# A change to a kernel

A Trainium2 kernel in raw Bass. Each change is traced through the code before it is run; then its result is given, and at the end why.

## The inputs

The reference program's inputs, by name, type and shape:

~~~text
x: float32 [16, 256, 256]
ctx_1024: float32 [16, 77, 256]
L0_xattn_Wq: float32 [256, 256]
L0_xattn_bq: float32 [256]
L0_xattn_Wkv: float32 [256, 512]
L0_xattn_bkv: float32 [512]
L0_xattn_Wp: float32 [256, 256]
L0_xattn_bp: float32 [256]
L0_ffn_ln_g: float32 [256]
L0_ffn_ln_b: float32 [256]
L0_ffn_router_w: float32 [256, 8]
L0_ffn_eg: float32 [8, 256]
L0_ffn_eb: float32 [8, 256]
L0_ffn_W1: float32 [8, 256, 1024]
L0_ffn_b1: float32 [8, 1024]
L0_ffn_W2: float32 [8, 256, 1024]
L0_ffn_b2: float32 [8, 1024]
L0_ffn_Wo: float32 [8, 1024, 256]
L0_ffn_bo: float32 [8, 256]
~~~

## The kernel

This version passes the check below. Parts that the changes do not touch are left out, as marked.

~~~python
from contextlib import ExitStack
import numpy as np
import concourse.bass as bass
from concourse import mybir
from concourse.alu_op_type import AluOpType as ALU
F32 = mybir.dt.float32
F32R = mybir.dt.float32r
BF16 = mybir.dt.bfloat16
I32 = mybir.dt.int32
U32 = mybir.dt.uint32
ACTF = mybir.ActivationFunctionType
AXX = mybir.AxisListType.X
P = 128
BATCH, SEQ, D = 16, 256, 256
CTX = 77
HEADS, HD = 16, 16
EXPERTS, HIDDEN = 8, 1024
EPS = 1e-5
CLIP_OUT = 10000.0
CLIP_GATE = 20.0
TOKENS = BATCH * SEQ
NT = TOKENS // P
DC = D // P
HC = HIDDEN // P
HPC = HEADS // DC
KEYS = HEADS * CTX
KB = -(-KEYS // P)
TAIL = KEYS - (KB - 1) * P
BLOCK_HEADS = 3
VW = HD + 1
TILE = 512
SUBS = TILE // P
MAX_TILES = (2 * TOKENS + EXPERTS * (TILE - 1)) // TILE
SLOT_BLOCKS = MAX_TILES * SUBS
ROWS = TOKENS + P
C_IDENT = 0
C_TRI = C_IDENT + P
C_IOTA = C_TRI + P
C_KMASK = C_IOTA + P
C_VMASK = C_KMASK + HPC
C_TOKEN = C_VMASK + KB * BLOCK_HEADS
C_DUMP = C_TOKEN + NT
C_THR = C_DUMP + 1
NTHR = -(-TOKENS // TILE)
C_END = C_THR + NTHR
X_G, X_B, X_B1, X_B2 = 0, DC, 2 * DC, 2 * DC + HC
X_END = 2 * DC + 2 * HC
def block_heads(i):
    first = i * P // CTX
    last = min(i * P + P - 1, KEYS - 1) // CTX
    return first, last - first + 1
# ... lines 52 to 67 left out
    def __init__(self, sem):
        self.sem, self.count, self.items, self.reached = sem, 0, [], {}
    def do(self, fn):
        self.items.append(fn)
    def sig(self, fn):
        self.count += 1
        self.items.append(lambda e: fn(e).then_inc(self.sem, 1))
        return self.sem, self.count
    def wait(self, *tokens):
        for sem, value in tokens:
            if self.reached.get(id(sem), 0) < value:
                self.reached[id(sem)] = value
                self.items.append(lambda e, sem=sem, value=value: e.wait_ge(sem, value))
    def then(self, fn):
        token = self.sig(fn)
        self.wait(token)
        return token
    def dma(self, flow, out, in_):
        flow.count += 16
        self.items.append(lambda e: e.dma_start(out, in_).then_inc(flow.sem, 16))
        return flow.sem, flow.count
    def emit(self, engine):
        for item in self.items:
            item(engine)
class Flow:
    def __init__(self, sem):
        self.sem, self.count = sem, 0
    @property
    def token(self):
        return self.sem, self.count
def build(nc, a, out):
    ctx = ExitStack()
    scope = [ctx]
    def sb(name, shape, dt=F32):
        return scope[-1].enter_context(nc.sbuf_tensor(name, shape, dt))
    def sem(name):
        return ctx.enter_context(nc.semaphore(name))
    def flow(name):
        return Flow(sem(name))
    PR = 4
    with ctx:
        z_rows = nc.dram_tensor("z_rows", [ROWS, D], F32, kind="Internal").ap()
        v_flat = nc.dram_tensor("v_flat", [BATCH, KEYS, VW], F32, kind="Internal").ap()
# ... lines 111 to 124 left out
        banks = [ctx.enter_context(nc.psum_tensor(f"bank{i}", [P, 512], F32)) for i in range(8)]
# ... lines 126 to 140 left out
        for i, n in enumerate(("bv", "bp", "ln_g", "ln_b")):
            sp.dma(f_const, rows[:, i, :], a[n].broadcast_to([P, D]))
        t_const = f_const.token
        XR, XBR, XFR = 8, 8, 4
# ... lines 145 to 178 left out
        def take(kind, free, queue):
            n = turn[kind] % len(free)
            turn[kind] += 1
            if free[n]:
                queue.wait(free[n])
            return n
        t = {}
        SCALE = 1.0 / float(np.sqrt(HD))
        bq_scaled = sb("bq_scaled", [P, DC])
        dve.wait(t_const)
        t_bq = dve.sig(lambda e: e.tensor_scalar(bq_scaled[:, :], qk_bias[:, 0:DC], SCALE, None,
                                                 ALU.mult))
        t_half = pool.sig(lambda e: e.memset(half[:, :], -0.5))
        t_zero = pool.sig(lambda e: e.memset(zeros[:, :], 0.0))
        t_ones = [pool.sig(lambda e, i=i: e.memset(v_sb[i][:, :, HD:VW], 1.0)) for i in range(2)]
        def load_x(i):
            if i >= XR:
                sp.wait(t["xb", i - XR], t["xn", i - XR])
            t["x", i] = sp.dma(f_x[i % XR], xs[i % XR][:, :], a["x"][i * P:(i + 1) * P, :])
        def load_ctx(b):
            if b >= 2:
                sp.wait(t["ctx_t", b - 2])
            t["ctx", b] = sp.dma(f_ctx[b % 2], cs[b % 2][:, :], a["ctx"][b * CTX:(b + 1) * CTX, :])
        def rsqrt_on_pool(dst, src):
            pool.then(lambda e: e.tensor_scalar(dst, src, EPS, None, ALU.add))
            return pool.then(lambda e: e.tensor_tensor(dst, dst, half[:, :], ALU.pow))
        def norm_stats(which, i, src):
            st = stats[:, which, i, :]
            mv = small[:, i, 4 * which:4 * which + 2]
            dve.then(lambda e: e.bn_stats(st, src))
            return dve.sig(lambda e: e.bn_aggr(mv, st))
        def keys_values(b):
# ... lines 211 to 221 left out
            tok = act.sig(lambda e: e.activation(c_t[:, :, :], ps[:, 0:DC * CTX].rearrange(
                "p (c k) -> p c k", c=DC), ACTF.Copy))
            misc_free[n] = tok
            n = take("misc", misc_free, pe)
# ... lines 226 to 241 left out
            for m in range(DC):
                tok = act.sig(lambda e, m=m: e.activation(
                    k_t[:, m, :], psk[:, m * CTX:(m + 1) * CTX], ACTF.Identity,
                    bias=qk_bias[:, DC + m:DC + m + 1]))
            misc_free[n] = tok
# ... lines 247 to 249 left out
            for m in range(DC):
                tok = pool.sig(lambda e, m=m: e.tensor_tensor(
                    k_blocks[b % 2][:, m, :, :],
                    k_t[:, m, :].unsqueeze(1).broadcast_to([P, HPC, CTX]),
                    const[:, C_KMASK:C_KMASK + HPC].unsqueeze(2).broadcast_to([P, HPC, CTX]),
                    ALU.mult))
            t["k_blocks", b] = tok
            dve.wait(tv, t_const, t_ones[1])
            if b >= 2:
                dve.wait(t["v_store", b - 2])
            tok = dve.sig(lambda e: e.tensor_tensor(
                v_sb[b % 2][:, :, 0:HD],
                psv[0:CTX, 0:D].rearrange("k (h d) -> k h d", h=HEADS),
                bv_row[0:CTX, :].rearrange("k (h d) -> k h d", h=HEADS), ALU.add))
            misc_free[nv] = tok
            sp.wait(tok)
# ... lines 266 to 268 left out
        def load_values(b):
            sp.wait(t["v_store", b])
            if b >= 2:
                sp.wait(t["v_blocks", b - 2])
            full = (KB - 1) * P
            sp.dma(f_vload[b % 2], v_rep[b % 2][:, 0:KB - 1, :],
                   v_flat[b][0:full, :].rearrange("(i p) d -> p i d", p=P))
            t["v_load", b] = sp.dma(f_vload[b % 2], v_rep[b % 2][0:TAIL, KB - 1, :],
                                    v_flat[b][full:KEYS, :])
        def spread_values(b):
# ... lines 279 to 283 left out
            for j in range(BLOCK_HEADS):
                for parts, lo, hi in ((P, 0, KB - 1), (TAIL, KB - 1, KB)):
                    tok = pool.sig(lambda e, j=j, parts=parts, lo=lo, hi=hi: e.tensor_tensor(
                        v_blocks[b % 2][0:parts, lo:hi, j, :], v_rep[b % 2][0:parts, lo:hi, :],
                        vm[0:parts, lo:hi, j:j + 1].broadcast_to([parts, hi - lo, VW]),
                        ALU.mult))
            t["v_blocks", b] = tok
        def x_stats(i):
            dve.wait(t["x", i])
            tok = norm_stats(0, i, xs[i % XR][:, :])
            pool.wait(tok, t_half)
            sm = small[:, i, :]
            t["x_stats", i] = rsqrt_on_pool(sm[:, 2:3], sm[:, 1:2])
        def x_norm(i):
            src, sm = xs[i % XR], small[:, i, :]
            dve.wait(t["x_stats", i])
            if i >= 2:
                dve.wait(t["xn_t", i - 2])
            t["xn", i] = dve.sig(lambda e: e.tensor_scalar(
                xn[i % 2][:, :], src[:, :], sm[:, 0:1], sm[:, 2:3], ALU.subtract, ALU.mult))
            pool.wait(t_const)
            if i >= XBR:
                pool.wait(t["x1", i - XBR])
            t["xb", i] = pool.sig(lambda e: e.tensor_tensor(
                xb[i % XBR][:, :], src[:, :], bp_row, ALU.add))
        def transpose_xn(i):
            b, s = divmod(i, 2)
# ... lines 311 to 320 left out
            tok = act.sig(lambda e: e.activation(
                xn_t[b % 2][:, :, s * P:(s + 1) * P],
                ps[:, 0:DC * P].rearrange("p (c k) -> p c k", c=DC), ACTF.Copy))
            misc_free[n] = tok
            t["xn_t_sb", i] = tok
        def queries(b):
# ... lines 327 to 338 left out
            for m in range(DC):
                tok = act.sig(lambda e, m=m: e.activation(
                    q_t[b % 2][:, m, :], ps[:, m * SEQ:(m + 1) * SEQ], ACTF.Identity,
                    bias=bq_scaled[:, m:m + 1], scale=SCALE))
            misc_free[n] = tok
            t["q", b] = tok
        HPB = HPC // 2
        def scores(i, u):
# ... lines 347 to 359 left out
            dve.wait(tok)
            if u == 0 and i >= 2:
                dve.wait(t["probs_t", i - 2])
            dve.then(lambda e: e.tensor_reduce(mx, view, AXX, ALU.max))
            tok = dve.sig(lambda e: e.tensor_tensor(
                probs[i % 2][:, h0:h0 + HPB, :], view,
                mx.unsqueeze(2).broadcast_to([P, HPB, CTX]), ALU.subtract))
            score_free[n] = tok
            if g == 1:
                act.wait(tok)
                part = probs[i % 2][:, m * HPC:(m + 1) * HPC, :]
                t["probs", i, m] = act.sig(lambda e: e.activation(part, part, ACTF.Exp))
        def transpose_probs(i, g):
            n = take("trans", trans_free, pe)
# ... lines 374 to 386 left out
            whole = [k for k in blocks if k < KB - 1]
            pieces = [(P, 0, len(whole))] + ([(TAIL, len(whole), len(blocks))]
                                             if len(whole) < len(blocks) else [])
            for parts, lo, hi in pieces:
                dst = probs_t[i % 2][0:parts, blocks[0] + lo:blocks[0] + hi, :]
                src = ps[0:parts, lo * P:hi * P].rearrange("p (j k) -> p j k", k=P)
                if queue is act:
                    tok = act.sig(lambda e, dst=dst, src=src: e.activation(dst, src, ACTF.Copy))
                else:
                    tok = dve.sig(lambda e, dst=dst, src=src: e.tensor_copy(dst, src))
            trans_free[n] = tok
            t["probs_t_sb", i, g] = tok
        def values(i):
            nonlocal value_free
            b = i // 2
            if value_free:
                pe.wait(value_free)
            pe.wait(t["v_blocks", b])
            for k in range(KB):
                if k % 4 == 0:
                    pe.wait(t["probs_t_sb", i, k // 4])
                first, nh = block_heads(k)
                size = P if k < KB - 1 else TAIL
                tok = pe.sig(lambda e, k=k, first=first, nh=nh, size=size: e.matmul(
                    value_bank[:, first * VW:(first + nh) * VW],
                    probs_t[i % 2][0:size, k, :],
                    v_blocks[b % 2][0:size, k, 0:nh, :].rearrange("p j d -> p (j d)"),
                    start=(k == 0), stop=(k == KB - 1), skip_group_check=True))
            t["values", i] = tok
            dve.wait(tok)
            view = value_bank[:, 0:HEADS * VW].rearrange("p (h d) -> p h d", h=HEADS)
            dve.then(lambda e: e.reciprocal(recip[i % 2][:, :].unsqueeze(2), view[:, :, HD:VW]))
            if i >= 2:
                dve.wait(t["attn_t", i - 2])
            tok = dve.sig(lambda e: e.tensor_tensor(
                attn[i % 2][:, :].rearrange("p (h d) -> p h d", h=HEADS), view[:, :, 0:HD],
                recip[i % 2][:, :].unsqueeze(2).broadcast_to([P, HEADS, HD]), ALU.mult))
            value_free = tok
            t["attn", i] = tok
        def transposed_tile(i, src, src_token, dst, dst_readers, name):
# ... lines 427 to 434 left out
            tok = act.sig(lambda e: e.activation(
                dst[:, :, :], ps[:, 0:DC * P].rearrange("p (c k) -> p c k", c=DC), ACTF.Copy))
            misc_free[n] = tok
            return tok
        def transpose_attn(i):
            t["attn_t_sb", i] = transposed_tile(
                i, attn[i % 2], t["attn", i], attn_t[i % 2],
                [t["proj", i - 2]] if i >= 2 else [], "attn_t")
        def project(i):
# ... lines 444 to 454 left out
            tok = dve.sig(lambda e: e.tensor_tensor(x1[i % 3][:, :], ps[:, 0:D], xb[i % XBR][:, :],
                                                    ALU.add))
            misc_free[n] = tok
            t["x1", i] = tok
# ... lines 459 to 465 left out
            rsqrt_on_pool(r1, sm[:, 5:6])
            pool.then(lambda e: e.tensor_tensor(r2, r1, r1, ALU.mult))
            pool.then(lambda e: e.tensor_tensor(r2, r2, sm[:, 5:6], ALU.mult))
            rsqrt_on_pool(r2, r2)
            t["x1_stats", i] = pool.sig(lambda e: e.tensor_tensor(sm[:, 6:7], r1, r2, ALU.mult))
        def x1_norm(i):
            sm = small[:, i, :]
# ... lines 473 to 475 left out
            tok = dve.sig(lambda e: e.tensor_scalar(y[i % 2][:, :], x1[i % 3][:, :], sm[:, 4:5],
                                                    sm[:, 6:7], ALU.subtract, ALU.mult))
            pool.wait(tok)
            if i >= XFR:
                pool.wait(t["xf_t", i - XFR], t["z", i - XFR])
            pool.then(lambda e: e.tensor_tensor(xf[i % XFR][:, :], y[i % 2][:, :], g_row,
                                                ALU.mult))
            t["xf", i] = pool.sig(lambda e: e.tensor_tensor(xf[i % XFR][:, :],
                                                            xf[i % XFR][:, :], b_row, ALU.add))
        def xf_stats(i):
            dve.wait(t["xf", i])
            tok = norm_stats(2, i, xf[i % XFR][:, :])
            sm = small[:, i, :]
            pool.wait(tok)
            t["xf_stats", i] = rsqrt_on_pool(sm[:, 10:11], sm[:, 9:10])
        def finish_norm(i):
            sm = small[:, i, :]
            dve.wait(t["xf_stats", i])
            if i >= 3:
                dve.wait(t["z_store", i - 3])
            tok = dve.sig(lambda e: e.tensor_scalar(z[i % 3][:, :], xf[i % XFR][:, :], sm[:, 8:9],
                                                    sm[:, 10:11], ALU.subtract, ALU.mult))
            t["z", i] = tok
            sp.wait(tok)
            t["z_store", i] = sp.dma(f_z[i % 3], z_rows[i * P:(i + 1) * P, :], z[i % 3][:, :])
        def transpose_xf(i):
            t["xf_t_sb", i] = transposed_tile(
                i, xf[i % XFR], t["xf", i], xf_t[i % 2],
                [t["logits_mm", i - 2]] if i >= 2 else [], "xf_t")
        def route_logits(i):
# ... lines 506 to 513 left out
            act.wait(tok)
            tok = act.sig(lambda e: e.activation(logits[:, i, :], ps[:, 0:EXPERTS], ACTF.Copy))
            misc_free[n] = tok
            t["logits", i] = tok
        def best_experts(i):
            dve.wait(t["logits", i])
            dve.then(lambda e: e.max(best[:, i, :], logits[:, i, :]))
            t["best", i] = dve.sig(lambda e: e.max_index(best_idx[:, i, :], best[:, i, :],
                                                         logits[:, i, :]))
        for i in range(XR):
            load_x(i)
        load_ctx(0)
        for dst, n in ((wk, "wk"), (wv, "wv"), (wq, "wq"), (wp, "wp"), (router, "router")):
            sp.dma(f_weights, dst[:, :, :], a[n].rearrange("(c p) n -> p c n", p=P))
        t_weights = f_weights.token
        load_ctx(1)
        sp.wait(t_zero)
        sp.dma(f_dump, z_rows[TOKENS:ROWS, :], zeros[:, :])
        sp.dma(f_dump, out[TOKENS:ROWS, :], zeros[:, :])
        def step(fn, tile, *more):
            if 0 <= tile < NT:
                fn(tile, *more)
        for i in range(-5, NT + 6):
            even = i % 2 == 0
            nb = i // 2 + 1
            if i + 7 >= XR:
                step(load_x, i + 7)
            step(scores, i, 0)
            step(scores, i, 1)
            step(transpose_probs, i - 1, 0)
            step(scores, i, 2)
            step(transpose_attn, i - 2)
            step(transpose_probs, i - 1, 1)
            step(scores, i, 3)
            step(x1_norm, i - 3)
            step(transpose_probs, i - 1, 2)
            step(project, i - 2)
            if not even and 0 <= nb < BATCH:
                queries(nb)
            step(xf_stats, i - 4)
            step(finish_norm, i - 5)
            step(x_stats, i + 5)
            step(transpose_xn, i + 3)
            step(x_norm, i + 4)
            step(values, i - 1)
            if even and 0 <= nb < BATCH:
                keys_values(nb)
                if nb + 2 < BATCH:
                    load_ctx(nb + 2)
            step(transpose_xf, i - 4)
            if not even and 0 <= nb < BATCH:
                load_values(nb)
                spread_values(nb)
            step(route_logits, i - 5)
            step(best_experts, i - 6)
        scope.pop().close()
        stage1_stores = [t[n, i] for n in ("x1_store", "z_store") for i in range(NT - 3, NT)]
        pick = sb("pick", [P, 2, NT])
        gates = sb("gates", [P, 2, NT])
        gate_sum = sb("gate_sum", [P, NT])
        chosen = sb("chosen", [P, 2, NT, EXPERTS])
        both = sb("both", [P, NT, EXPERTS], BF16)
        tri = sb("tri", [P, P], BF16)
        ones = sb("ones", [P, P], BF16)
        totals = sb("totals", [P, NT, EXPERTS])
        running = sb("running", [P, EXPERTS, NT])
        zero8 = sb("zero8", [P, NT])
        place = sb("place", [P, NT, EXPERTS])
        over = sb("over", [P, EXPERTS, NTHR])
        n_tiles = sb("n_tiles", [P, EXPERTS])
        tile_end = sb("tile_end", [P, EXPERTS])
        tile_start = sb("tile_start", [P, EXPERTS])
        base = sb("base", [P, EXPERTS])
        begun = sb("begun", [1, MAX_TILES, EXPERTS])
        tile_expert_f = sb("tile_expert_f", [1, MAX_TILES])
        tile_expert = sb("tile_expert", [1, MAX_TILES], I32)
        slot = sb("slot", [P, 2, NT])
        slot_i = sb("slot_i", [P, 2, NT], I32)
        hi_lo_i = sb("hi_lo_i", [P, 2, 2, NT], I32)
        hi_lo = sb("hi_lo", [P, 2, 2, NT])
        filled = sb("filled", [P, 2, SLOT_BLOCKS])
        dump = sb("dump", [P, SLOT_BLOCKS])
        row_of = sb("row_of", [P, SLOT_BLOCKS], I32)
        iota = const[:, C_IOTA:C_IOTA + P]
        dve.wait(t_const)
        dve.sig(lambda e: e.tensor_copy(tri[:, :], const[:, C_TRI:C_TRI + P]))
        dve.sig(lambda e: e.memset(ones[:, :], 1.0))
        dve.sig(lambda e: e.memset(zero8[:, :], 0.0))
        dve.wait(t["best", NT - 1])
        tok2 = dve.then(lambda e: e.tensor_tensor(gates[:, 1, :], best[:, :, 1], best[:, :, 0],
                                                  ALU.subtract))
        act.wait(tok2)
        tok2 = act.sig(lambda e: e.activation(gates[:, 1, :], gates[:, 1, :], ACTF.Exp))
        dve.then(lambda e: e.tensor_copy(pick[:, :, :], best_idx[:, :, 0:2].rearrange(
            "p t k -> p k t")))
        for k in range(2):
            tok = dve.sig(lambda e, k=k: e.tensor_tensor(
                chosen[:, k, :, :], pick[:, k, :].unsqueeze(2).broadcast_to([P, NT, EXPERTS]),
                iota[:, 0:EXPERTS].unsqueeze(1).broadcast_to([P, NT, EXPERTS]), ALU.is_equal))
        dve.wait(tok)
        tok = dve.sig(lambda e: e.tensor_tensor(both[:, :, :], chosen[:, 0, :, :],
                                                chosen[:, 1, :, :], ALU.add))
        pe.wait(tok)
        pe.wait(*[f for f in score_free if f])
        flat_both = both[:, :, :].rearrange("p t e -> p (t e)")
        nte = NT * EXPERTS
        tok_pre = pe.sig(lambda e: e.matmul(banks[0][:, 0:nte], tri[:, :], flat_both, start=True,
                                            stop=True))
        tok_tot = pe.sig(lambda e: e.matmul(banks[1][:, 0:nte], ones[:, :], flat_both, start=True,
                                            stop=True))
        dve.wait(tok2)
        dve.then(lambda e: e.tensor_scalar(gate_sum[:, :], gates[:, 1, :], 1.0, None, ALU.add))
        dve.then(lambda e: e.reciprocal(gates[:, 0, :], gate_sum[:, :]))
        t_gates = dve.sig(lambda e: e.tensor_tensor(gates[:, 1, :], gates[:, 1, :],
                                                    gates[:, 0, :], ALU.mult))
        dve.wait(tok_tot)
        dve.then(lambda e: e.tensor_copy(totals[:, :, :], banks[1][:, 0:nte].rearrange(
            "p (t e) -> p t e", t=NT)))
        for x in range(EXPERTS):
            tok = dve.sig(lambda e, x=x: e.tensor_tensor_scan(
                running[:, x, :], totals[:, :, x], zero8[:, :], 0.0, ALU.add, ALU.add))
        dve.wait(tok)
        dve.then(lambda e: e.tensor_tensor(
            over[:, :, :], running[:, :, NT - 1:NT].broadcast_to([P, EXPERTS, NTHR]),
            const[:, C_THR:C_THR + NTHR].unsqueeze(1).broadcast_to([P, EXPERTS, NTHR]),
            ALU.is_gt))
        dve.then(lambda e: e.tensor_reduce(n_tiles[:, :], over[:, :, :], AXX, ALU.add))
        dve.then(lambda e: e.tensor_tensor_scan(tile_end[:, :], n_tiles[:, :],
                                                zero8[:, 0:EXPERTS], 0.0, ALU.add, ALU.add))
        dve.then(lambda e: e.tensor_tensor(tile_start[:, :], tile_end[:, :], n_tiles[:, :],
                                           ALU.subtract))
        dve.then(lambda e: e.tensor_scalar(base[:, :], tile_start[:, :], float(TILE), None,
                                           ALU.mult))
        dve.then(lambda e: e.tensor_tensor(
            begun[:, :, :],
            tile_start[0:1, :].unsqueeze(1).broadcast_to([1, MAX_TILES, EXPERTS]),
            iota[0:1, 0:MAX_TILES].unsqueeze(2).broadcast_to([1, MAX_TILES, EXPERTS]),
            ALU.is_le))
        dve.then(lambda e: e.tensor_reduce(tile_expert_f[:, :], begun[:, :, :], AXX, ALU.add))
        t_tile_expert = dve.sig(lambda e: e.tensor_scalar(
            tile_expert[:, :], tile_expert_f[:, :], -1.0, None, ALU.add))
        dve.wait(tok_pre)
        dve.then(lambda e: e.tensor_tensor(
            place[:, :, :], banks[0][:, 0:nte].rearrange("p (t e) -> p t e", t=NT),
            running[:, :, :].rearrange("p e t -> p t e"), ALU.add))
        dve.then(lambda e: e.tensor_tensor(place[:, :, :], place[:, :, :], totals[:, :, :],
                                           ALU.subtract))
        dve.then(lambda e: e.tensor_tensor(
            place[:, :, :], place[:, :, :],
            base[:, :].unsqueeze(1).broadcast_to([P, NT, EXPERTS]), ALU.add))
        for k in range(2):
            dve.then(lambda e, k=k: e.tensor_tensor(chosen[:, k, :, :], chosen[:, k, :, :],
                                                    place[:, :, :], ALU.mult))
            tok = dve.sig(lambda e, k=k: e.tensor_reduce(slot[:, k, :], chosen[:, k, :, :], AXX,
                                                         ALU.add))
        dve.wait(tok)
        dve.then(lambda e: e.tensor_copy(slot_i[:, :, :], slot[:, :, :]))
        dve.sig(lambda e: e.tensor_single_scalar(hi_lo_i[:, 0, :, :], slot_i[:, :, :], 7,
                                                 ALU.logical_shift_right))
        dve.then(lambda e: e.tensor_single_scalar(hi_lo_i[:, 1, :, :], slot_i[:, :, :], P - 1,
                                                  ALU.bitwise_and))
        dve.then(lambda e: e.tensor_copy(hi_lo[:, :, :, :], hi_lo_i[:, :, :, :]))
        raw = [sb(f"raw{i}", [P, 2, HIDDEN]) for i in range(3)]
        wh = [sb(f"wh{i}", [P, 3, 2, HIDDEN], F32R) for i in range(2)]
        wl = [sb(f"wl{i}", [P, 3, 2, HIDDEN], F32R) for i in range(2)]
        par = [sb(f"par{i}", [P, X_END]) for i in range(PR)]
        bo_row = [sb(f"bo_row{i}", [P, D]) for i in range(PR)]
        FILL = 8
        scope.append(ExitStack())
        at_lo = [sb(f"at_lo{i}", [P, FILL, P]) for i in range(2)]
        at_hi = [sb(f"at_hi{i}", [P, FILL, SLOT_BLOCKS]) for i in range(2)]
        at_value = [sb(f"at_value{i}", [P, FILL, 2, SLOT_BLOCKS]) for i in range(2)]
        scope.pop().close()
        fill_bank = banks[2]
        def fill(g):
            k, i0 = divmod(g * FILL, NT)
            q = g % 2
            lo, hi = (hi_lo[:, w, k, i0:i0 + FILL] for w in (1, 0))
            if g >= 2:
                dve.wait(t["fill", g - 2])
            dve.sig(lambda e: e.tensor_tensor(
                at_lo[q][:, :, :], lo.unsqueeze(2).broadcast_to([P, FILL, P]),
                iota.unsqueeze(1).broadcast_to([P, FILL, P]), ALU.is_equal))
            shape = [P, FILL, SLOT_BLOCKS]
            tok = dve.sig(lambda e: e.tensor_tensor(
                at_hi[q][:, :, :], hi.unsqueeze(2).broadcast_to(shape),
                iota[:, 0:SLOT_BLOCKS].unsqueeze(1).broadcast_to(shape), ALU.is_equal))
            act.wait(tok)
            for n in range(FILL):
                tok_a = act.sig(lambda e, n=n: e.activation(
                    at_value[q][:, n, 0, :], at_hi[q][:, n, :], ACTF.Copy,
                    scale=const[:, C_TOKEN + i0 + n:C_TOKEN + i0 + n + 1]))
            pool.wait(tok, t_gates)
            tok_p = pool.sig(lambda e: e.tensor_tensor(
                at_value[q][:, :, 1, :], at_hi[q][:, :, :],
                gates[:, k, i0:i0 + FILL].unsqueeze(2).broadcast_to(shape), ALU.mult))
            pe.wait(tok_a, tok_p)
            for n in range(FILL):
                tok = pe.sig(lambda e, n=n: e.matmul(
                    fill_bank[:, 0:2 * SLOT_BLOCKS], at_lo[q][:, n, :],
                    at_value[q][:, n, :, :].rearrange("p w s -> p (w s)"),
                    start=(g == 0 and n == 0),
                    stop=((g + 1) * FILL == 2 * NT and n == FILL - 1)))
            t["fill", g] = tok
        zg = [sb(f"zg{i}", [P, SUBS, D]) for i in range(2)]
        xa = [sb(f"xa{i}", [P, TILE]) for i in range(DC)]
        xh = [sb(f"xh{i}", [P, DC, TILE], F32R) for i in range(2)]
        xl = [sb(f"xl{i}", [P, DC, TILE], F32R) for i in range(2)]
        gate_in = [sb(f"gate_in{i}", [P, TILE]) for i in range(3)]
        hid = [sb(f"hid{i}", [P, TILE]) for i in range(2)]
        HR = 4
        hh = [sb(f"hh{i}", [P, TILE], F32R) for i in range(HR)]
        hl = [sb(f"hl{i}", [P, TILE], F32R) for i in range(HR)]
        yo = [sb(f"yo{i}", [P, 2, D]) for i in range(2)]
        up_bank = [banks[0], banks[1]]
        gate_bank = [banks[3], banks[4]]
        down_bank = [banks[5], banks[6]]
        x_bank = [banks[2], banks[7]]
        src_of = (a["W1"].rearrange("e (c p) n -> e p c n", p=P),
                  a["W2"].rearrange("e (c p) n -> e p c n", p=P),
                  a["Wo"].rearrange("e (a m p) n -> e p a m n", a=2, p=P))
        expert_reg = {}
        def load_expert(j):
            if j == 0:
                sp.wait(t_tile_expert, *stage1_stores)
            if j >= PR:
                sp.wait(t["tile_done", j - PR])
            fl = f_par[j % PR]
            fl.count += 32
            def issue(e):
                expert_reg[j] = e.value_load(tile_expert[0:1, j:j + 1], min_val=0,
                                             max_val=EXPERTS - 1)
                e.dma_start(par[j % PR][:, :], a["par"][bass.ds(expert_reg[j], 1)].rearrange(
                    "e p n -> (e p) n")).then_inc(fl.sem, 16)
                e.dma_start(bo_row[j % PR][:, :], a["bo"][bass.ds(expert_reg[j], 1), :]
                            .broadcast_to([P, D])).then_inc(fl.sem, 16)
            sp.do(issue)
            t["par", j] = fl.token
        def load_matrix(j, w):
            if j:
                sp.wait(t["split", j - 1, w])
            fl = f_raw[w]
            fl.count += 16
            def issue(e):
                src = src_of[w][bass.ds(expert_reg[j], 1)]
                if w == 2:
                    dst = raw[w][:, :, :].rearrange("p a (m n) -> p a m n", n=D)
                    src = src.rearrange("e p a m n -> (e p) a m n")
                else:
                    dst = raw[w][:, :, :]
                    src = src.rearrange("e p c n -> (e p) c n")
                return e.dma_start(dst, src).then_inc(fl.sem, 16)
            sp.do(issue)
            t["raw", j, w] = fl.token
        def high_weights(j, w, c):
            act.wait(t["raw", j, w])
            if j >= 2:
                act.wait(t["down" if w == 2 else "up", j - 2, HC - 1])
            t["high", j, w, c] = act.sig(lambda e: e.activation(
                wh[j % 2][:, w, c, :], raw[w][:, c, :], ACTF.Copy))
        def low_weights(j, w, c):
            dve.wait(t["high", j, w, c])
            t["split", j, w] = dve.sig(lambda e: e.tensor_tensor(
                wl[j % 2][:, w, c, :], raw[w][:, c, :], wh[j % 2][:, w, c, :].bitcast(F32),
                ALU.subtract))
        def gather(j):
            if j == 0:
                pool.wait(t_rows, f_dump.token, *stage1_stores)
            if j >= 2:
                pool.wait(t["x_t", j - 2])
            fl = f_gather[j % 2]
            for s in range(SUBS):
                fl.count += 16
                blk = j * SUBS + s
                pool.do(lambda e, s=s, blk=blk: e.indirect_dma_start(
                    out=zg[j % 2][:, s, :], out_offset=None, in_=z_rows,
                    in_offset=bass.IndirectOffsetOnAxis(ap=row_of[:, blk:blk + 1], axis=0))
                    .then_inc(fl.sem, 16))
            t["gather", j] = fl.token
        def transpose_rows(j):
            pe.wait(t["gather", j])
            for c in range(DC):
                if j:
                    pe.wait(t["xa", j - 1, c])
                for s in range(SUBS):
                    tok = pe.sig(lambda e, c=c, s=s: e.transpose(
                        x_bank[c][:, s * P:(s + 1) * P], zg[j % 2][:, s, c * P:(c + 1) * P],
                        ident))
            t["x_t", j] = tok
        def scale_rows(j, c):
            act.wait(t["x_t", j], t["par", j])
            if j:
                act.wait(t["xl", j - 1, c])
            t["xa", j, c] = act.sig(lambda e: e.activation(
                xa[c][:, :], x_bank[c][:, 0:TILE], ACTF.Identity,
                scale=par[j % PR][:, X_G + c:X_G + c + 1],
                bias=par[j % PR][:, X_B + c:X_B + c + 1]))
        def high_rows(j, c):
            act.wait(t["xa", j, c])
            if j >= 2:
                act.wait(t["up", j - 2, HC - 1])
            t["xh", j, c] = act.sig(lambda e: e.activation(xh[j % 2][:, c, :], xa[c][:, :],
                                                           ACTF.Copy))
        def low_rows(j, c):
            dve.wait(t["xh", j, c])
            t["xl", j, c] = dve.sig(lambda e: e.tensor_tensor(
                xl[j % 2][:, c, :], xa[c][:, :], xh[j % 2][:, c, :].bitcast(F32),
                ALU.subtract))
        def up(j, m):
            q, n = j % 2, (j * HC + m) % 2
            if m == 0:
                pe.wait(t["xl", j, DC - 1])
            for w, ps, reader in ((1, gate_bank[n], "gate_free"), (0, up_bank[n], "gated")):
                if m == 0:
                    pe.wait(t["split", j, w])
                if (reader, j * HC + m - 2) in t:
                    pe.wait(t[reader, j * HC + m - 2])
                products = [(wh, xh[q]), (wh, xl[q]), (wl, xh[q])]
                for c in range(DC):
                    for k, (ws, xx) in enumerate(products):
                        tok = pe.sig(lambda e, ws=ws, xx=xx, c=c, k=k, w=w, ps=ps: e.matmul(
                            ps[:, 0:TILE], ws[q][:, w, c, m * P:(m + 1) * P], xx[:, c, :],
                            start=(c == 0 and k == 0), stop=(c == DC - 1 and k == 2)))
                t["up" if w == 0 else "gate", j, m] = tok
        def gate_to_sbuf(j, m):
            n = j * HC + m
            gi, bias = gate_in[n % 3], par[j % PR][:, X_B2 + m:X_B2 + m + 1]
            act.wait(t["gate", j, m], t["par", j])
            if n >= 3:
                act.wait(t["gated", n - 3])
            t["gate_free", n] = act.sig(lambda e: e.activation(
                gi[:, :], gate_bank[n % 2][:, 0:TILE], ACTF.Identity, bias=bias))
        def clip_gate(j, m):
            n = j * HC + m
            gi = gate_in[n % 3]
            dve.wait(t["gate_free", n])
            t["clipped", n] = dve.sig(lambda e: e.tensor_scalar(
                gi[:, :], gi[:, :], CLIP_GATE, -CLIP_GATE, ALU.min, ALU.max))
        def silu_gate(j, m):
            n = j * HC + m
            gi = gate_in[n % 3]
            act.wait(t["clipped", n])
            t["silu", n] = act.sig(lambda e: e.activation(gi[:, :], gi[:, :], ACTF.Silu))
        def gated(j, m):
            n = j * HC + m
            gi, h, bias = gate_in[n % 3], hid[n % 2], par[j % PR][:, X_B1 + m:X_B1 + m + 1]
            dve.wait(t["silu", n], t["up", j, m])
            t["gated", n] = dve.then(lambda e: e.scalar_tensor_tensor(
                h[:, :], up_bank[n % 2][:, 0:TILE], bias, gi[:, :], ALU.add, ALU.mult))
            t["hid", n] = dve.sig(lambda e: e.tensor_scalar(
                h[:, :], h[:, :], CLIP_OUT, -CLIP_OUT, ALU.min, ALU.max))
        def high_hidden(j, m):
            n = j * HC + m
            act.wait(t["hid", n])
            if n >= HR:
                act.wait(t[("down",) + divmod(n - HR, HC)])
            t["hh", n] = act.sig(lambda e: e.activation(hh[n % HR][:, :], hid[n % 2][:, :],
                                                        ACTF.Copy))
        def low_hidden(j, m):
            n = j * HC + m
            dve.wait(t["hh", n])
            t["hidden", j, m] = dve.sig(lambda e: e.tensor_tensor(
                hl[n % HR][:, :], hid[n % 2][:, :], hh[n % HR][:, :].bitcast(F32),
                ALU.subtract))
        def down(j, m):
            q, r = j % 2, (j * HC + m) % HR
            if m == 0 and j:
                pe.wait(*[t["down_free", j - 1, s] for s in range(-(-SUBS // 2))])
            if m == 0:
                pe.wait(t["split", j, 2])
            pe.wait(t["hidden", j, m])
            for s in range(SUBS):
                ps = down_bank[s // 2]
                w_of = lambda ws: ws[q][:, 2, m // 4, (m % 4) * D:(m % 4 + 1) * D]
                for k, (hs, ws) in enumerate(((hh, wh), (hh, wl), (hl, wh))):
                    tok = pe.sig(lambda e, s=s, k=k, hs=hs, w=w_of(ws), ps=ps: e.matmul(
                        ps[:, (s % 2) * D:(s % 2 + 1) * D], hs[r][:, s * P:(s + 1) * P], w,
                        start=(m == 0 and k == 0 and s % 2 == 0),
                        stop=(m == HC - 1 and k == 2), skip_group_check=True))
            t["down", j, m] = tok
        def finish_tile(j):
            q = j % 2
            for s2 in range(-(-SUBS // 2)):
                n = min(2, SUBS - 2 * s2)
                o = yo[s2][:, 0:n, :]
                dve.wait(t["down", j, HC - 1])
                if j:
                    dve.wait(t["scattered", j - 1])
                tok = dve.then(lambda e, s2=s2, n=n, o=o: e.tensor_tensor(
                    o, down_bank[s2][:, 0:n * D].rearrange("p (s d) -> p s d", d=D),
                    bo_row[j % PR][:, :].unsqueeze(1).broadcast_to([P, n, D]), ALU.add))
                t["down_free", j, s2] = tok
                t["tile_done", j] = tok
                tok = dve.sig(lambda e, o=o: e.tensor_scalar(o, o, CLIP_OUT, -CLIP_OUT, ALU.min,
                                                             ALU.max))
                act.wait(tok, t_gate)
                for s in range(n):
                    blk = j * SUBS + 2 * s2 + s
                    tok = act.sig(lambda e, s=s, s2=s2, blk=blk: e.activation(
                        yo[s2][:, s, :], yo[s2][:, s, :], ACTF.Copy,
                        scale=filled[:, 1, blk:blk + 1]))
                    pool.wait(tok)
                    if f_scatter.count:
                        pool.wait(f_scatter.token)
                    f_scatter.count += 16
                    pool.do(lambda e, s=s, s2=s2, blk=blk: e.indirect_dma_start(
                        out=out, out_offset=bass.IndirectOffsetOnAxis(
                            ap=row_of[:, blk:blk + 1], axis=0),
                        in_=yo[s2][:, s, :], in_offset=None, bounds_check=ROWS - 1,
                        oob_is_err=True, compute_op=ALU.add).then_inc(f_scatter.sem, 16))
            t["scattered", j] = f_scatter.token
        PIECES = {0: (1, 0), 1: (1, 1), 3: (0, 0), 4: (0, 1), 6: (2, 0), 7: (2, 1)}
        ROWS_T, ROWS_SCALE, ROWS_H, ROWS_L = 3, 4, 5, 6
        load_expert(0)
        for w in (1, 0, 2):
            load_matrix(0, w)
        first_pieces = list(PIECES.values())
        for g in range(2 * NT // FILL):
            fill(g)
            if g >= 2 and first_pieces:
                w, c = first_pieces.pop(0)
                high_weights(0, w, c)
                low_weights(0, w, c)
        dve.wait(t["fill", 2 * NT // FILL - 1])
        t_gate = dve.then(lambda e: e.tensor_copy(filled[:, :, :], fill_bank[
            :, 0:2 * SLOT_BLOCKS].rearrange("p (w s) -> p w s", w=2)))
        dve.then(lambda e: e.tensor_scalar(dump[:, :], filled[:, 0, :], 0.0,
                                           const[:, C_DUMP:C_DUMP + 1], ALU.is_equal, ALU.mult))
        t_rows = dve.sig(lambda e: e.scalar_tensor_tensor(
            row_of[:, :], filled[:, 0, :], -1.0, dump[:, :], ALU.add, ALU.add))
        gather(0)
        load_expert(1)
        for w in (1, 0, 2):
            load_matrix(1, w)
        transpose_rows(0)
        for c in range(DC):
            scale_rows(0, c)
            high_rows(0, c)
            low_rows(0, c)
        LAG = 4
        def chunk(fn, n):
            if 0 <= n < MAX_TILES * HC:
                fn(*divmod(n, HC))
        def piece(fn, n):
            j, m = divmod(n, HC)
            if n >= 0 and j + 1 < MAX_TILES and m in PIECES:
                w, c = PIECES[m]
                fn(j + 1, w, c)
                if fn is low_weights and c == 1 and j + 2 < MAX_TILES:
                    load_matrix(j + 2, w)
        for n in range(MAX_TILES * HC + LAG):
            j, m = divmod(n, HC)
            more = j + 1 < MAX_TILES
            if m == 0 and more:
                gather(j + 1)
            if m == 0 and j + 2 < MAX_TILES:
                load_expert(j + 2)
            chunk(up, n)
            chunk(high_hidden, n - 2)
            chunk(silu_gate, n - 1)
            chunk(gate_to_sbuf, n)
            if more and m == ROWS_H:
                for c in range(DC):
                    high_rows(j + 1, c)
            piece(high_weights, n)
            chunk(low_hidden, n - 2)
            chunk(gated, n - 1)
            chunk(clip_gate, n)
            if more and m == ROWS_L:
                for c in range(DC):
                    low_rows(j + 1, c)
            piece(low_weights, n - 1)
            if n >= LAG:
                jd, md = divmod(n - LAG, HC)
                down(jd, md)
                if md == HC - 1:
                    finish_tile(jd)
            if more and m == ROWS_T:
                transpose_rows(j + 1)
            if more and m == ROWS_SCALE:
                for c in range(DC):
                    scale_rows(j + 1, c)
        pool.wait(f_scatter.token)
        block = ctx.enter_context(nc.Block())
        block.sync(lambda e: sp.emit(e))
        block.gpsimd(lambda e: pool.emit(e))
        block.scalar(lambda e: act.emit(e))
        block.vector(lambda e: dve.emit(e))
        block.tensor(lambda e: pe.emit(e))
def kernel(**inputs):
    import concourse.bacc as bacc
    from concourse.bass_utils import run_bass_kernel_spmd
    def columns(v):
        v = np.asarray(v)
        return v.reshape(-1, P).T
    def get(name):
        return np.asarray(inputs[name])
# ... lines 1011 to 1038 left out
    for name, v in arrays.items():
        v = np.ascontiguousarray(v)
        feed[f"in_{name}"] = v
        aps[name] = nc.dram_tensor(f"in_{name}", v.shape, mybir.dt.from_np(v.dtype),
                                   kind="ExternalInput").ap()
    out = nc.dram_tensor("out_rows", [ROWS, D], F32, kind="ExternalOutput").ap()
# ... lines 1045 to 1048 left out
~~~

## The check

Each version is built for the chip and then run in the instruction-level simulator with its race detector on. The run must end, and the outputs must be finite and agree with the reference within bounds. A version can fail by a data race, a semaphore race, a deadlock, NaN or inf, wrong values, a read of memory that it has not written, or a refusal by the build. The simulator fills memory that was never written with NaN and refuses most reads of bytes that still belong to an earlier tile. The race detector takes semaphore waits and drains, with what follows from them, as order. Queue order serves between TensorE's matmuls and transposes, except in the row-tile case below; on another engine it does not order a compute instruction's write after an earlier compute instruction's read, whatever the distance. It also counts as data races, when nothing orders them, two engines on one PSUM bank and 32-partition quadrant, reads included; two matmuls from different row tiles of one tiling mode into one bank and quadrant; and two Pool instructions in which different Q7 cores both read or both write the same 16 partitions, the cores being counted from each operand's start partition. A wait on an engine's compute instruction covers its earlier compute instructions. Most reads of SBUF or PSUM bytes last written under another tensor's name are refused, padding included.

## Change 1, to the kernel above

~~~diff
--- before.py
+++ after.py
@@ -571,6 +571,8 @@
         pick = sb("pick", [P, 2, NT])
         gates = sb("gates", [P, 2, NT])
         gate_sum = sb("gate_sum", [P, NT])
+        gate_h = sb("gate_h", [P, 2, NT], F32R)
+        gate_l = sb("gate_l", [P, 2, NT])
         chosen = sb("chosen", [P, 2, NT, EXPERTS])
         both = sb("both", [P, NT, EXPERTS], BF16)
         tri = sb("tri", [P, P], BF16)
@@ -624,8 +626,10 @@
         dve.wait(tok2)
         dve.then(lambda e: e.tensor_scalar(gate_sum[:, :], gates[:, 1, :], 1.0, None, ALU.add))
         dve.then(lambda e: e.reciprocal(gates[:, 0, :], gate_sum[:, :]))
-        t_gates = dve.sig(lambda e: e.tensor_tensor(gates[:, 1, :], gates[:, 1, :],
-                                                    gates[:, 0, :], ALU.mult))
+        tok2 = dve.sig(lambda e: e.tensor_tensor(gates[:, 1, :], gates[:, 1, :],
+                                                 gates[:, 0, :], ALU.mult))
+        act.wait(tok2)
+        t_gate_h = act.sig(lambda e: e.activation(gate_h[:, :, :], gates[:, :, :], ACTF.Copy))
         dve.wait(tok_tot)
         dve.then(lambda e: e.tensor_copy(totals[:, :, :], banks[1][:, 0:nte].rearrange(
             "p (t e) -> p t e", t=NT)))
@@ -652,6 +656,9 @@
         dve.then(lambda e: e.tensor_reduce(tile_expert_f[:, :], begun[:, :, :], AXX, ALU.add))
         t_tile_expert = dve.sig(lambda e: e.tensor_scalar(
             tile_expert[:, :], tile_expert_f[:, :], -1.0, None, ALU.add))
+        dve.wait(t_gate_h)
+        t_gates = dve.sig(lambda e: e.tensor_tensor(gate_l[:, :, :], gates[:, :, :],
+                                                    gate_h[:, :, :].bitcast(F32), ALU.subtract))
         dve.wait(tok_pre)
         dve.then(lambda e: e.tensor_tensor(
             place[:, :, :], banks[0][:, 0:nte].rearrange("p (t e) -> p t e", t=NT),
@@ -680,9 +687,9 @@
         bo_row = [sb(f"bo_row{i}", [P, D]) for i in range(PR)]
         FILL = 8
         scope.append(ExitStack())
-        at_lo = [sb(f"at_lo{i}", [P, FILL, P]) for i in range(2)]
+        at_lo = [sb(f"at_lo{i}", [P, FILL, P], F32R) for i in range(2)]
         at_hi = [sb(f"at_hi{i}", [P, FILL, SLOT_BLOCKS]) for i in range(2)]
-        at_value = [sb(f"at_value{i}", [P, FILL, 2, SLOT_BLOCKS]) for i in range(2)]
+        at_value = [sb(f"at_value{i}", [P, FILL, 3, SLOT_BLOCKS], F32R) for i in range(2)]
         scope.pop().close()
         fill_bank = banks[2]
         def fill(g):
@@ -704,13 +711,15 @@
                     at_value[q][:, n, 0, :], at_hi[q][:, n, :], ACTF.Copy,
                     scale=const[:, C_TOKEN + i0 + n:C_TOKEN + i0 + n + 1]))
             pool.wait(tok, t_gates)
-            tok_p = pool.sig(lambda e: e.tensor_tensor(
-                at_value[q][:, :, 1, :], at_hi[q][:, :, :],
-                gates[:, k, i0:i0 + FILL].unsqueeze(2).broadcast_to(shape), ALU.mult))
+            for w, part in ((1, gate_h[:, k, i0:i0 + FILL].bitcast(F32)),
+                            (2, gate_l[:, k, i0:i0 + FILL])):
+                tok_p = pool.sig(lambda e, w=w, part=part: e.tensor_tensor(
+                    at_value[q][:, :, w, :], at_hi[q][:, :, :],
+                    part.unsqueeze(2).broadcast_to(shape), ALU.mult))
             pe.wait(tok_a, tok_p)
             for n in range(FILL):
                 tok = pe.sig(lambda e, n=n: e.matmul(
-                    fill_bank[:, 0:2 * SLOT_BLOCKS], at_lo[q][:, n, :],
+                    fill_bank[:, 0:3 * SLOT_BLOCKS], at_lo[q][:, n, :],
                     at_value[q][:, n, :, :].rearrange("p w s -> p (w s)"),
                     start=(g == 0 and n == 0),
                     stop=((g + 1) * FILL == 2 * NT and n == FILL - 1)))
@@ -928,19 +937,24 @@
         for w in (1, 0, 2):
             load_matrix(0, w)
         first_pieces = list(PIECES.values())
-        for g in range(2 * NT // FILL):
-            fill(g)
-            if g >= 2 and first_pieces:
-                w, c = first_pieces.pop(0)
-                high_weights(0, w, c)
-                low_weights(0, w, c)
+        groups = 2 * NT // FILL
+        for g in range(groups + 2):
+            if g < groups:
+                fill(g)
+            if 0 <= g - 1 < len(first_pieces):
+                high_weights(0, *first_pieces[g - 1])
+            if 0 <= g - 2 < len(first_pieces):
+                low_weights(0, *first_pieces[g - 2])
         dve.wait(t["fill", 2 * NT // FILL - 1])
-        t_gate = dve.then(lambda e: e.tensor_copy(filled[:, :, :], fill_bank[
+        dve.then(lambda e: e.tensor_copy(filled[:, :, :], fill_bank[
             :, 0:2 * SLOT_BLOCKS].rearrange("p (w s) -> p w s", w=2)))
         dve.then(lambda e: e.tensor_scalar(dump[:, :], filled[:, 0, :], 0.0,
                                            const[:, C_DUMP:C_DUMP + 1], ALU.is_equal, ALU.mult))
         t_rows = dve.sig(lambda e: e.scalar_tensor_tensor(
             row_of[:, :], filled[:, 0, :], -1.0, dump[:, :], ALU.add, ALU.add))
+        t_gate = dve.sig(lambda e: e.tensor_tensor(
+            filled[:, 1, :], filled[:, 1, :], fill_bank[:, 2 * SLOT_BLOCKS:3 * SLOT_BLOCKS],
+            ALU.add))
         gather(0)
         load_expert(1)
         for w in (1, 0, 2):
~~~

### Trace

1. Hunks, in order.
 - (a) New tensors `gate_h` [P,2,NT] F32R and `gate_l` [P,2,NT] F32, 256 bytes per partition each.
 - (b) The gate product becomes `tok2`; ACT copies `gates` to `gate_h`, token `t_gate_h`.
 - (c) After `t_tile_expert`, DVE waits `t_gate_h` and writes `gate_l`; this is the new `t_gates`.
 - (d) `at_lo` and `at_value` become F32R; `at_value` has 3 planes instead of 2.
 - (e) `fill` issues two Pool products (planes 1 and 2); the matmul covers `3 * SLOT_BLOCKS` columns of `banks[2]`.
 - (f) First weight pieces are staggered over `groups + 2` trips.
 - (g) The copy to `filled` loses its token name; `t_gate` becomes a DVE add reading `fill_bank` columns, placed after `t_rows`.

2. Numbers. TOKENS = 4096, NT = 32, MAX_TILES = (8192 + 8·511)//512 = 12280//512 = 23, SLOT_BLOCKS = 92. Three planes give 276 fp32 columns, 1104 bytes, inside one 2 KiB bank. Fill groups: 64/8 = 8.

3. Hunks (a) to (c): is `gate_h` ordered after both halves of `gates`? The half `gates[:, 0, :]` is written by a `dve.then` reciprocal, and `gates[:, 1, :]` by the op whose token is `tok2`; `act.wait(tok2)` covers both. The earlier `dve.wait(tok2)` has already used the old value, so rebinding the name does no harm. `gate_l` reads `gates` on DVE with no direct wait on the product, but `dve.wait(t_gate_h)` implies `tok2`. Pool waits `t_gates`, which follows `t_gate_h`, so both parts are written before Pool reads them. There is no cycle: ACT needs only a DVE op that comes earlier in the DVE queue.

4. Hunk (d), aliasing. `scope.pop().close()` frees the `at_*` tensors, and `zg`, `xa`, `xh` and so on take their place. Offsets from that point: `at_lo` 0–8192, `at_hi` 8192–14080, `at_value` 14080–31744 (previously ending at 25856). Later tensors: `zg` 0–8192, `xa` to 12288, `xh` to 20480, `xl` to 28672, `gate_in` from 28672. So `gate_in[0]` and `gate_in[1]` now overlap `at_value[1]`, which they did not before. Could `gate_in` be written while a fill matmul still reads? `gate_to_sbuf(0, 0)` has `act.wait(t["gate", j, m])`, a PE token later than every fill matmul, and those matmuls waited on `tok_a, tok_p`. Ordered. The peak is set by the later tensors (59392 > 31744), so only the 512 bytes of hunk (a) add to it.

5. Hunk (e): operands and slots. Pool reads SBUF only and writes SBUF, with all operands starting at partition 0, so the cores agree between the two products. Planes 1 and 2 are disjoint and ACT writes plane 0. `w` and `part` are bound as defaults. PE waits the last `tok_p`, which covers the first product. Reuse at g = 2: `dve.wait(t["fill", 0])`, then `tok` carries that to ACT and Pool, so slot 0 is free; g = 7 uses slot 1 after fill 5. Both matmul operands are F32R, as in `up`, and each is written as F32R by its producer. The Trainium skill does not say how many mantissa bits F32R keeps, so exactness of token numbers up to 4096 is not decided by it; `gate_h` plus `gate_l` is the same split as for the weights.

6. Hunk (f). The first-pieces list has 6 entries. High runs at g = 1..6, low at g = 2..7; g = 8, 9 do nothing. At g = 2, `low_weights(0, 1, 0)` uses `t["high", 0, 1, 0]`, set at g = 1. ACT waits `t["raw", 0, w]`, from an SP DMA that depends only on `t_tile_expert` and stage-1 stores. That chain needs nothing from fill, so a deadlock does not arise. All six pairs are issued, and `t["split", 0, w]` exists for w = 0, 1, 2.

7. Hunk (g), operand legality and same-engine order. The add takes `filled[:, 1, :]` from SBUF and one PSUM input, columns 184 to 275; the Trainium skill's PSUM page permits VectorE one PSUM tensor input. The copy to `filled` is a `dve.then`, so the add sees it. `finish_tile` waits `t_gate` before using `filled[:, 1, ...]` as a scale, so the consumer is ordered.

8. Who next writes `fill_bank`? `fill_bank = banks[2]`, and `x_bank = [banks[2], banks[7]]`. The first later writer is `transpose_rows(0)` with c = 0: `x_bank[c][:, s * P:(s + 1) * P]`, s = 0..3, covering columns 0 to 511 on all partitions. Does PE wait for the DVE add? The only wait at j = 0 is `pe.wait(t["gather", j])`; `if j: pe.wait(t["xa", j - 1, c])` is skipped.

9. What does `t["gather", 0]` carry? `gather(0)` has `pool.wait(t_rows, f_dump.token, *stage1_stores)`. The DVE order is: copy, dump, `t_rows`, then the add for `t_gate`. A wait on `t_rows` covers the copy (before the change, the only DVE read of the fill result in this bank), but not the add, which is issued after `t_rows`. `f_dump` and the stage-1 stores are older still.

10. Could some other PE wait cover it? After fill, PE's next entry is `transpose_rows(0)`; its earlier waits are on `tok_a, tok_p` of fill 7, which precede the add. Waits on `t["xl", 0, ...]` and `t["split", ...]` come only in `up`, after the transposes. `t_gate` itself is waited only by ACT in `finish_tile`, which is much later. So the DVE read of bank 2, columns 184–275, and the PE transpose writes to columns 128–383 (s = 1, 2) have no order between them; even the s = 0 write shares bank and quadrants with that read. In time the gather's DMA latency probably lets the add finish first, but the detector counts order by semaphores, and the Trainium skill's PSUM page asks for a semaphore guard by bank and quadrant.

11. Weighing. The unordered pair in steps 8 to 10 rests entirely on printed lines and exists on every schedule. Its values would likely come out right, so wrong numbers would not show first. A build refusal of the new F32R operands remains a small possibility. The forecast is a data race on `banks[2]` between the DVE add for `t_gate` and the PE transposes of tile 0.

Verdict before the run: it fails with a data race (chance of passing: 5 in 100).

### Result

The version failed with a data race.

~~~text
PsumBankConflict: PSUM bank conflict (core 0): PE WRITE(bank2) and the earlier DVE READ(bank2) both use PSUM bank 2, partitions 0-31, and nothing orders them: the earlier instruction is DVE instruction #819 and engine PE is only synchronized with DVE instructions through #818.
Prior Instruction I-6943 : DVE TensorTensor out=[dt.float32@filled_set+92:[[184, 128], [1, 92]]] in=[dt.float32@filled_set+92:[[184, 128], [1, 92]], dt.float32@bank2_set+184:[[512, 128], [1, 92]]] op=AluOpType.add  update:S[dve_done]++1
Current Instruction I-10718 :  PE Matmult wait:S[f_gather0]>=64 out=[dt.float32@bank2_set:[[512, 128], [1, 128]]] in=[dt.float32@const_set:[[463, 128], [1, 128]], dt.float32@zg0_set:[[1024, 128], [1, 128]]] start_tensor_calc=True stop_tensor_calc=True is_transpose=True tile_size=(128, 128) tile_position=(0, 0)  update:S[pe_done]++1
~~~

## Trying a fix

Steps 8 to 10 found it: I-6943, DVE #819, is the `t_gate` add on bank 2; I-10718 is tile 0's first transpose, whose gather reaches only #818, `t_rows`. PE must wait on `t_gate` first; waiting there keeps the gather ahead of the add.

~~~diff
--- before.py
+++ after.py
@@ -960,4 +960,5 @@
         for w in (1, 0, 2):
             load_matrix(1, w)
+        pe.wait(t_gate)
         transpose_rows(0)
         for c in range(DC):
~~~

PE queues the wait before every later write of `banks[2]`, so the add's read is ordered. No cycle arises: the add needs only the finished fill and earlier DVE work. Counts and space stay as they were. `zg`, `xa` and `gate_in` reuse of the fill buffers is ordered through the fill matmuls. What remains is a value risk hidden so far: token numbers up to 4096 pass through F32R operands in one product. Chance of passing: 88 in 100.

The patched version passed the check.

The run confirms that ordering PE after the `t_gate` add clears the conflict, and no second fault showed; the patched version was not run on a chip. It is a cure: the wait gives up only the overlap of the first transposes with the add, which was the race. Waiting for `t_gate` in `gather(0)`, or issuing the add before `t_rows`, would also serve, with the gather held back. The patch does not order the gather before the add: it only leaves the gather free to start once `t_rows` is signalled. The forecast's worry over F32R token numbers did not show within the check's bounds.

## Why change 1 failed

The deciding rule is the check's: two engines on one PSUM bank and 32-partition quadrant conflict when nothing orders them, reads included, even at disjoint columns. Before the change the last DVE read of the bank was the copy to `filled`, issued before `t_rows`, so the gather's wait covered it.

The Trainium skill's PSUM page agrees: an overlap raises `PSUM_COLLISION` and can spoil the read. The gather's latency makes an overlap on a chip unlikely but guarantees nothing.

The trace in hindsight. The forecast was right, by the true cause. Steps 8 to 10 decided it, and step 10 also said that "even the s = 0 write shares bank and quadrants with that read", which is the pair printed.

Recounted: 276 columns, 1104 bytes, 31744 and 59392 bytes, 8 groups, and trips 1 to 6 and 2 to 7 all hold. One clause of step 10 is false: PE waits on `t["split", ...]` do not come only in `up`, since `down` has `pe.wait(t["split", j, 2])`. That wait too comes after the transposes, so the conclusion stands.

Step 5 left open the F32R exactness and step 11 a build refusal. The failing version already got through the build, and the patched version, which leaves the F32R operands alone, shows values within the bounds of the simulator's check.

To carry over. When a change adds a later read of a PSUM bank after the token that releases the bank's next writer, follow that writer's waits back and confirm they cover the new read, by bank and quadrant, not by columns.
